# A change to a kernel

A Trainium2 kernel in raw Bass. Each change is traced through the code before it is run; then its result is given, and at the end why.

## The inputs

The reference program's inputs, by name, type and shape:

~~~text
x: float32 [32, 64, 1024]
itok_B_78_3631: int32 [32]
itok_B_0_23: int32 [32]
L0_cond_log_dt: float32 [64]
L0_cond_C: float32 [64, 64, 2]
L0_cond_log_A_real: float32 [64, 64]
L0_cond_A_imag: float32 [64, 64]
L0_cond_D: float32 [64]
L1_cond_W: float32 [1024, 1024]
L1_cond_b: float32 [1024]
L1_cond_lora_As: float32 [32, 1024, 16]
L1_cond_lora_Bs: float32 [32, 16, 1024]
~~~

## The kernel

This version passes the check below. Parts that the changes do not touch are left out, as marked.

~~~python
from contextlib import ExitStack
import concourse.bass as bass
from concourse import mybir
ALU = mybir.AluOpType
ACT = mybir.ActivationFunctionType
AX_X = mybir.AxisListType.X
F32 = mybir.dt.float32
F32R = mybir.dt.float32r
I32 = mybir.dt.int32
P = 128
B, H, L = 32, 64, 1024
N = 64
Q = 128
ND = L // Q
G = 8
NG = H // G
R = 16
SLOTS = 32
NT = B // 2
WARM = 16
PI = 3.141592653589793
TWO_PI = 6.2831850
ROUND = 12582912.0
# ... lines 24 to 26 left out
NJ = Q + 1
MA, MB = 8, 16
C_J, C_EYE, C_M2, C_OFF, C_OFFX, C_LPOS, C_EXP, C_BM, C_SEL, C_END = (
    0, 129, 257, 321, 322, 323, 331, 355, 483, 485)
def constants():
    import numpy as np
    c = np.zeros((P, C_END), np.float32)
    p = np.arange(P)
# ... lines 35 to 47 left out
def conv_then_lora(nc, xT, xB, par, dvec, lens, slots, wT, bias2, loraA, loraB, consts, out):
    kpad = nc.dram_tensor("kpad", [2, G, 2 * Q], F32, kind="Internal").ap()
    with ExitStack() as ctx:
        def sb(name, shape, dt=F32, stack=ctx):
            return stack.enter_context(nc.sbuf_tensor(name, shape, dt))
        def sem(name):
            return ctx.enter_context(nc.semaphore(name))
# ... lines 55 to 59 left out
        before = ExitStack()
# ... lines 61 to 63 left out
        cst = sb("cst", [P, C_END])
# ... lines 65 to 67 left out
        KB = 3 * 32 + 2
# ... lines 69 to 71 left out
        bias_in, bias_hi = scratch[ones_rows, ND - 1, :], scratch[ones_rows, ND - 2, :]
        one = ExitStack()
        modes = sb("modes", [P, H + G, MB + MA], stack=one)
        mag = sb("mag", [P, G, NJ], stack=one)
        turn = sb("turn", [P, G, NJ], stack=one)
        phase = sb("phase", [P, G, NJ], stack=one)
        pows = sb("pows", [P, G, NJ], stack=one)
        vin = sb("vin", [P, G, P], stack=one)
        rot = sb("rot", [P, G, 2, N], stack=one)
        exps, toep, st = [], [], []
        def group_buffers(u):
            exps.append(sb(f"exps{u}", [P, G, Q], stack=one))
            toep.append(sb(f"toep{u}", [P, G, Q], stack=one))
            st.append(sb(f"st{u}", [P, G, ND - 1, B], stack=one))
        group_buffers(0)
        sa = sb("sa", [P, G, B], stack=one)
        sx = sb("sx", [P, G, B], stack=one)
        freq = sb("freq", [P, H + G], stack=one)
        lam_own = sb("lam_own", [P, H], stack=one)
        lam_cross = sb("lam_cross", [P, H], stack=one)
        coef = sb("coef", [P, H + G, 2], stack=one)
        len_sb = sb("len_sb", [P, B], I32, stack=one)
        d_sb = sb("d_sb", [G, NG], stack=one)
        kcol = sb("kcol", [P, G], stack=one)
        krow = sb("krow", [G, Q], stack=one)
        group_buffers(1)
        prm = exps[1][:].rearrange("p g j -> p (g j)")[:, 0:5 * H].rearrange("p (k h) -> p k h", k=5)
        zero = toep[1][0:2 * G, 0, :]
        one.close()
        two = ExitStack()
        a_raw = [sb(f"a_raw{u}", [P, 2, P], stack=two) for u in range(2)]
        b_raw = [sb(f"b_raw{u}", [2 * R, L], stack=two) for u in range(2)]
        xt = [sb(f"xt{u}", [P, ND, 2, H], stack=two) for u in range(2)]
        a_f = [sb(f"a_f{u}", [P, ND, 2 * R], stack=two) for u in range(2)]
        h_sum = sb("h_sum", [2 * R, P], stack=two)
        h_f32 = sb("h_f32", [2 * R, P], stack=two)
        zt = sb("zt", [P, ND, 2, H], stack=two)
# ... lines 109 to 114 left out
        psU = ctx.enter_context(nc.psum_tensor("psU", [P, G, 256], F32))
        psY = ctx.enter_context(nc.psum_tensor("psY", [P, 2, 512], F32))
        psV = ctx.enter_context(nc.psum_tensor("psV", [P, 2, 512], F32))
# ... lines 118 to 122 left out
        zeros_stored = sem("zeros_stored")
        k_stored = sem("k_stored")
        toep_ready = [sem(f"toep_ready{u}") for u in range(2)]
        dve_step = sem("dve_step")
# ... lines 127 to 133 left out
        whole_ready = sem("whole_ready")
        frac_ready = sem("frac_ready")
        sin_ready = sem("sin_ready")
        modes_ready = sem("modes_ready")
        mag_ready = sem("mag_ready")
        coef_ready = sem("coef_ready")
        rot_ready = sem("rot_ready")
        exps_ready = sem("exps_ready")
        fwd_ready = sem("fwd_ready")
        v_made = sem("v_made")
        v_ready = sem("v_ready")
        u_ready = sem("u_ready")
        kcol_ready = sem("kcol_ready")
        k_turned = sem("k_turned")
        krow_ready = sem("krow_ready")
        scan_step = sem("scan_step")
        crossed = sem("crossed")
        u_copied = sem("u_copied")
        pool_step = sem("pool_step")
        two_c = sem("two_c")
        y_ready = sem("y_ready")
        y_taken = sem("y_taken")
        mask_ready = sem("mask_ready")
        w_eye = sem("w_eye")
        w_hi_ready = sem("w_hi_ready")
        w_lo_ready = sem("w_lo_ready")
# ... lines 160 to 181 left out
        STEPS = 5 * (ND - 2)
        HELPED = ND - 2
        CG = 4
        HS = CG + 4
        EARLY = H - G
        YQ = G // 2
        def scan_base(q):
            return 0 if isinstance(q, int) and q == 0 else q * STEPS - HELPED
        def scan_end(q):
            return scan_base(q) + STEPS - (HELPED if isinstance(q, int) and q in (0, NG - 1) else 0)
        def wait_layer1(eng):
            eng.wait_ge(y_taken, 2 + NG * YQ)
        def fraction(eng, q):
            eng.wait_ge(whole_ready, q + 1)
            eng.tensor_tensor(phase[:], turn[:], phase[:], ALU.subtract).then_inc(frac_ready, 1)
        def powers(eng, q, half):
            eng.wait_ge(sin_ready, q + 1)
            eng.wait_ge(mag_ready, q + 2)
            if not (isinstance(q, int) and q == 0):
                eng.wait_ge(v_made, q * 2 - 2 + half + 1)
                eng.wait_ge(fwd_ready, q * 2 - 2 + half + 1)
            rows = slice(4 * half, 4 * half + 4)
            eng.tensor_tensor(pows[:, rows, :], phase[:, rows, :], mag[:, rows, :],
                              ALU.mult).then_inc(exps_ready, 1)
        def rotation(eng, q):
            if not (isinstance(q, int) and q == 0):
                eng.wait_ge(v_made, q * 2)
            else:
                eng.wait_ge(coef_ready, 4)
            eng.tensor_tensor(rot[:].rearrange("p c a n -> p (c a) n"),
                               cst[:, C_M2:C_M2 + N].unsqueeze(1).to_broadcast([P, 2 * G, N]),
                               coef[:, bass.ds(q * G, G), :].rearrange("p c a -> p (c a)").unsqueeze(2)
                               .to_broadcast([P, 2 * G, N]), ALU.mult).then_inc(rot_ready, 1)
        block = ctx.enter_context(nc.Block())
        @block.sync
        def _(sp):
            def load_x(g, u):
                sp.dma_start(x[:, bass.ds(g * G, G), :], xT[:, bass.ds(g * G, G), :]).then_inc(in_x[u], 16)
            def load_w(g):
                sp.dma_start(w_raw[:, bass.ds(g, 1), :], wT[:, bass.ds(g, 1), :]).then_inc(in_w, 16)
            def toeplitz(q, u):
                sp.wait_ge(krow_ready, q * 2 + 2)
                sp.dma_start(kpad[u, :, Q:2 * Q], krow[:]).then_inc(k_stored, 16)
                sp.wait_ge(k_stored, q * 16 + 16)
                if not isinstance(q, int) or q > 1:
                    sp.wait_ge(y_ready, q * YQ - YQ)
                src = bass.AP(tensor=kpad.tensor, offset=u * G * 2 * Q + 1, ap=[[1, P], [2 * Q, G], [1, Q]])
                sp.dma_start(toep[u][:], src).then_inc(toep_ready[u], 16)
            sp.dma_start(prm, par).then_inc(in_par, 16)
            sp.dma_start(len_sb[:], lens).then_inc(in_small, 16)
            sp.dma_start(d_sb[:], dvec).then_inc(in_small, 16)
            sp.dma_start(slot_ids[:], slots).then_inc(in_small, 16)
            load_x(0, 0)
            sp.wait_ge(zeros_made, 1)
            sp.dma_start(kpad[:, :, 0:Q].rearrange("u c q -> (u c) q"), zero).then_inc(zeros_stored, 16)
            load_x(1, 1)
            load_w(0)
            sp.wait_ge(zeros_stored, 16)
            toeplitz(0, 0)
            def group(g, u, i, more_x=True):
                if more_x:
                    sp.wait_ge(in_x[u], i * 16 + 16)
                    load_x(g + 2, u)
                sp.wait_ge(in_w, g * 16 + 16)
                load_w(g + 1)
                toeplitz(g + 1, 1 - u)
# ... lines 248 to 253 left out
            def load_xt(t, u):
                sp.dma_start(xt[u][:].rearrange("p d b h -> p (d b h)"), xB[bass.ds(t * P, P), :]).then_inc(in_xt[u], 16)
            def load_ab(t, u):
                for k in range(2):
                    s = sp.value_load(slot_ids[0:1, bass.ds(t * 2 + k, 1)], min_val=0, max_val=SLOTS - 1)
                    sp.dma_start(a_raw[u][:, k, :],
                                 loraA[bass.ds(s, 1)].rearrange("s p f -> (s p) f")).then_inc(in_a[u], 16)
                    sp.dma_start(b_raw[u][R * k:R * k + R, :],
                                 loraB[bass.ds(s, 1)].rearrange("s r f -> (s r) f")).then_inc(in_b[u], 16)
            sp.wait_ge(mag_ready, NG + 2)
            sp.wait_ge(sin_ready, NG + 1)
            for u in range(2):
                load_xt(u, u)
                load_ab(u, u)
            def tile(t, u, last=False):
                if not last:
                    sp.wait_ge(a_ready, t + 1)
                    sp.wait_ge(b_ready, t + 1)
                    load_ab(t + 2, u)
                    sp.wait_ge(h_ready, t + 1)
                    load_xt(t + 2, u)
                for half in range(2):
                    sp.wait_ge(out_taken, t * 2 + 4 + half + 1)
                    cols = slice(512 * half, 512 * half + 512)
                    sp.dma_start(out[bass.ds(t * P, P), cols], res[u][:, cols]).then_inc(out_stored[u], 16)
            with sp.Fori(0, NT // 2 - 1) as i:
                for u in range(2):
                    tile(i * 2 + u, u)
            for u in range(2):
                tile(NT - 2 + u, u, last=True)
            for u in range(2):
                sp.wait_ge(out_stored[u], 32 * (NT // 2 + 1))
        @block.tensor
        def _(pe):
            def make_v(q):
                pe.wait_ge(rot_ready, q + 1)
                for half in range(2):
                    pe.wait_ge(exps_ready, q * 2 + half + 1)
                    if not (isinstance(q, int) and q == 0):
                        pe.wait_ge(v_ready, q * 2 - 2 + half + 1)
                        if half == 0:
                            pe.wait_ge(krow_ready, q * 2)
                    for k in range(4):
                        c = 4 * half + k
                        mm = pe.matmul(psV[:, half, k * P:(k + 1) * P], pows[:, c, 0:Q],
                                       rot[:, c, :, :].rearrange("p a n -> p (a n)"), start=True, stop=True)
                    mm.then_inc(v_made, 1)
            def inject(q, u, i):
                pe.wait_ge(in_x[u], i * 16 + 16)
                for half in range(2):
                    pe.wait_ge(v_ready, q * 2 + half + 1)
                    if not (isinstance(q, int) and q == 0):
                        pe.wait_ge(u_copied, q * 2 - 2 + half + 1)
                    if isinstance(q, int) and q == 2 and half == 0:
                        pe.wait_ge(y_taken, 2 + YQ)
                    for k in range(4):
                        c = 4 * half + k
                        mm = pe.matmul(psU[:, c, 0:(ND - 1) * B], vin[:, c, :],
                                       x[:, bass.ds(q * G + c, 1), 0:(ND - 1) * B].rearrange("p a f -> p (a f)"),
                                       start=True, stop=True)
                    mm.then_inc(u_ready, 1)
            def turn_k(q):
                pe.wait_ge(kcol_ready, q + 1)
                pe.matmul(psV[0:G, 0, 0:Q], kcol[:], cst[:, C_EYE:C_EYE + Q],
                          start=True, stop=True).then_inc(k_turned, 1)
            def outputs_apart(g, u, i):
                pe.wait_ge(toep_ready[u], i * 16 + 16)
                pe.wait_ge(u_copied, 4 if g == 0 else 2 * NG)
                for c in range(G):
                    pe.matmul(psU[:, c, :], toep[u][:, c, :], x[:, g * G + c, :], start=(c % 2 == 0), stop=False)
                pe.wait_ge(fwd_ready, g * 2 + 2)
                pe.wait_ge(scan_step, scan_end(g))
                for c in range(G):
                    mm = pe.matmul(psU[:, c, B:256], exps[u][:, c, :],
                                   st[u][:, c, :, :].rearrange("p d b -> p (d b)"), start=False, stop=(c % 2 == 1))
                    if c % 2 == 1:
                        mm.then_inc(y_ready, 1)
            def outputs(g, u, i):
                for r in range(YQ):
                    pe.wait_ge(y_taken, g * YQ + r + 1)
                    for k in range(2):
                        c = 2 * r + k
                        if c == 0:
                            pe.wait_ge(toep_ready[u], i * 16 + 16)
                        pe.matmul(psY[:, r % 2, k * 256:(k + 1) * 256], toep[u][:, c, :],
                                  x[:, bass.ds(g * G + c, 1), :].rearrange("p a f -> p (a f)"),
                                  start=True, stop=False)
                        if c % 4 == 0:
                            pe.wait_ge(fwd_ready, g * 2 + c // 4 + 1)
                        if c == 0:
                            pe.wait_ge(scan_step, scan_end(g))
                        mm = pe.matmul(psY[:, r % 2, k * 256 + B:(k + 1) * 256], exps[u][:, c, :],
                                       st[u][:, c, :, :].rearrange("p d b -> p (d b)"), start=False, stop=True)
                    mm.then_inc(y_ready, 1)
            pe.wait_ge(in_small, 64)
            pe.wait_ge(lam_args, 1)
            for _ in range(WARM):
                pe.matmul(psV[:, 0, 0:256], cst[:, C_EYE:C_EYE + P], cst[:, 0:256], start=True, stop=True)
            make_v(0)
            inject(0, 0, 0)
            turn_k(0)
            make_v(1)
            inject(1, 1, 0)
            turn_k(1)
            def group(g, u, i):
                if isinstance(g, int) and g == 0:
                    outputs_apart(g, u, i)
                else:
                    outputs(g, u, i)
                make_v(g + 2)
                inject(g + 2, u, i + 1)
                turn_k(g + 2)
            for u in range(2):
                group(u, u, 0)
            with pe.Fori(1, 3) as i:
                for u in range(2):
                    group(i * 2 + u, u, i)
            outputs(6, 0, 3)
            outputs_apart(7, 1, 3)
            pe.wait_ge(bias_ready, 2)
            pe.wait_ge(ones_made, 2)
            def tile(t, u):
                acc = psU[:, 4 * u:4 * u + 4, :].rearrange("p a f -> p (a f)")
                pe.wait_ge(xs_lo_ready, t + 1)
                pe.wait_ge(a_ready, t + 1)
                for c in range(ND):
                    k = c % CG
                    mm = pe.matmul(psY[32 * k:32 * k + 2 * R, u, 0:P], a_f[u][:, c, :],
                                   xt[u][:, c, :, :].rearrange("p b h -> p (b h)"),
                                   start=(c < CG), stop=(c >= ND - CG))
                mm.then_inc(h_ready, 1)
                pe.wait_ge(w_lo_ready, NG)
                pe.wait_ge(out_taken, t * 2 + 2)
                for half in range(2):
# ... lines 388 to 395 left out
                    pe.matmul(acc[:, cols], h_stk[u][:, :], b_stk[u][:, cols],
                              start=False, stop=True).then_inc(out_ready, 1)
            with pe.Fori(0, NT // 2) as i:
                for u in range(2):
                    tile(i * 2 + u, u)
        @block.scalar
        def _(act):
            def turns(q, part=range(G)):
                if isinstance(q, int) and q == 0:
                    act.wait_ge(in_small, 64)
                    act.wait_ge(freq_ready, 2)
                else:
                    act.wait_ge(frac_ready, q)
                for c in part:
                    a = act.activation(turn[:, c, :], cst[:, C_J:C_J + NJ], ACT.Identity,
                                       bias=cst[:, C_OFF:C_OFF + 1], scale=freq[:, bass.ds(q * G + c, 1)])
                if c == G - 1:
                    a.then_inc(turn_ready, 1)
            def sines(q):
                act.wait_ge(frac_ready, q + 1)
                act.activation(phase[:], phase[:], ACT.Sin, scale=TWO_PI).then_inc(sin_ready, 1)
            def forward(q, u):
                for half in range(2):
                    act.wait_ge(exps_ready, q * 2 + half + 1)
                    if half == 0 and not isinstance(q, int):
                        act.wait_ge(y_ready, q * YQ - YQ)
                    rows = slice(4 * half, 4 * half + 4)
                    act.activation(exps[u][:, rows, :], pows[:, rows, 1:NJ],
                                   ACT.Copy).then_inc(fwd_ready, 1)
            def copy_v(q):
                for half in range(2):
                    act.wait_ge(v_made, q * 2 + half + 1)
                    if not (isinstance(q, int) and q == 0):
                        act.wait_ge(u_ready, q * 2 - 2 + half + 1)
                        act.wait_ge(kcol_ready, q)
                    act.activation(vin[:, 4 * half:4 * half + 4, :].rearrange("p c s -> p (c s)"),
                                   psV[:, half, :], ACT.Copy).then_inc(v_ready, 1)
            def copy_u(q, u, halves=(0, 1)):
                for half in halves:
                    act.wait_ge(u_ready, q * 2 + half + 1)
                    if half == 0 and not isinstance(q, int):
                        act.wait_ge(y_ready, q * YQ - YQ)
                    rows = slice(4 * half, 4 * half + 4)
                    act.activation(st[u][:, rows, :, :].rearrange("p c d b -> p c (d b)"),
                                   psU[:, rows, 0:(ND - 1) * B], ACT.Copy).then_inc(u_copied, 1)
            def k_rows(q):
                act.wait_ge(k_turned, q + 1)
                if not (isinstance(q, int) and q == 0):
                    act.wait_ge(k_stored, q * 16)
                act.activation(krow[:, 1:Q], psV[0:G, 0, 1:Q], ACT.Copy).then_inc(krow_ready, 1)
                act.activation(krow[:, 0:1], psV[0:G, 0, 0:1], ACT.Identity,
                               bias=d_sb[:, bass.ds(q, 1)]).then_inc(krow_ready, 1)
            def split_w(g):
                act.wait_ge(w_eye, g + 1)
                act.activation(w_hi[:, bass.ds(g, 1), :], w_raw[:, bass.ds(g, 1), :],
                               ACT.Copy).then_inc(w_hi_ready, 1)
            def take_y(g, r):
                act.wait_ge(y_ready, g * YQ + r + 1)
                y = psY[:, r % 2, :].rearrange("p (a f) -> p a f", a=2)
                if isinstance(g, int) and g in (0, NG - 1):
                    y = psU[:, 2 * r:2 * r + 2, :]
                act.activation(x[:, bass.ds(g * G + 2 * r, 2), :], y, ACT.Copy).then_inc(y_taken, 1)
            act.dma_start(cst[:], consts).then_inc(in_small, 16)
            act.dma_start(bias_in, bias2).then_inc(in_bias, 16)
            act.wait_ge(in_bias, 16)
            act.activation(b_stk[0][ones_rows, :], bias_in, ACT.Copy).then_inc(bias_step, 1)
            act.wait_ge(in_small, 64)
            act.wait_ge(bias_step, 1)
            act.activation(bias_hi, b_stk[0][ones_rows, :].bitcast(F32), ACT.Identity,
                           scale=cst[ones_rows, C_SEL:C_SEL + 1]).then_inc(bias_step, 1)
            act.activation(bias_in, bias_in, ACT.Identity,
                           scale=cst[ones_rows, C_SEL + 1:C_SEL + 2]).then_inc(bias_step, 1)
            tmp = st[1][:].rearrange("p g d b -> p (g d b)")
            act.wait_ge(rates_ready, 2)
            act.activation(tmp[:, 4 * H:5 * H], tmp[:, 2 * H:3 * H], ACT.Tanh, scale=0.5).then_inc(act_param, 1)
            act.activation(tmp[:, 5 * H:6 * H], tmp[:, 2 * H:3 * H], ACT.Exp, scale=float(Q)).then_inc(act_param, 1)
            turns(0, range(G // 2, G))
            act.wait_ge(lam_args, 1)
            act.activation(modes[:, 0:H, :], modes[:, 0:H, :], ACT.Exp).then_inc(modes_ready, 1)
            act.wait_ge(lam_args, 2)
            act.activation(tmp[:, 8 * H:12 * H], tmp[:, 8 * H:12 * H], ACT.Sin, scale=TWO_PI).then_inc(act_param, 1)
            sines(0)
            turns(1)
            forward(0, 0)
            copy_v(0)
            sines(1)
            copy_u(0, 0)
            k_rows(0)
            forward(1, 1)
            copy_v(1)
            sines(2)
            copy_u(1, 1)
            def group(g, u):
                k_rows(g + 1)
                split_w(g)
                parts = ((0, 8, 8, 8, 8) if isinstance(g, int) and g == 0 else (0, 1, 4, 7, 8))
                for r in range(YQ):
                    if parts[r + 1] > parts[r]:
                        turns(g + 3, range(parts[r], parts[r + 1]))
                    take_y(g, r)
                copy_v(g + 2)
                forward(g + 2, u)
                copy_u(g + 2, u, (0,))
                if isinstance(g, int) and g == 0:
                    copy_u(g + 2, u, (1,))
                    sines(g + 3)
                else:
                    sines(g + 3)
                    copy_u(g + 2, u, (1,))
            group(0, 0)
            act.wait_ge(bias_ready, 1)
            act.activation(b_stk[1][ones_rows, :], b_stk[0][ones_rows, :].bitcast(F32), ACT.Copy).then_inc(bias_ready, 1)
            group(1, 1)
            with act.Fori(1, 3) as i:
# ... lines 510 to 517 left out
            def split_x(t, u):
                act.wait_ge(out_ready, t * 2 + 2)
                act.wait_ge(x1_ready, t)
                act.activation(xs_hi[u][:].rearrange("p d f -> p (d f)"),
                               xt[u][:].rearrange("p d b h -> p (d b h)"), ACT.Copy).then_inc(xs_hi_ready, 1)
            def gather_a(t, u, i):
                act.wait_ge(in_a[u], i * 32 + 32)
                act.activation(a_f[u][:].rearrange("p c (k r) -> p c k r", k=2),
                               a_raw[u][:].rearrange("p k (c r) -> p c k r", r=R), ACT.Copy).then_inc(a_ready, 1)
            def take(t, u, i):
                for half in range(2):
                    act.wait_ge(out_ready, t * 2 + 4 + half + 1)
                    if half == 0:
                        act.wait_ge(out_stored[u], i * 32 + 32)
                    act.activation(res[u][:, 512 * half:512 * half + 512],
                                   psU[:, 4 * u + 2 * half:4 * u + 2 * half + 2, :].rearrange("p a f -> p (a f)"),
                                   ACT.Copy).then_inc(out_taken, 1)
            def split_first(rows, count):
                act.wait_ge(x1_first, count)
                act.activation(xs_hi[0][:].rearrange("p d (b h) -> p d b h", b=2)[:, :, :, rows],
                               xt[0][:, :, :, rows], ACT.Copy).then_inc(first_hi, 1)
            gather_a(0, 0, 0)
            take_y(7, 1)
# ... lines 541 to 555 left out
        def _(dve):
            count = [0]
            def step(ins):
                mark(ins)
                dve.wait_ge(dve_step, count[0])
            def mark(ins):
                count[0] += 1
                ins.then_inc(dve_step, 1)
            tmp = st[1][:].rearrange("p g d b -> p (g d b)")
            def col(k, n=1):
                return tmp[:, k * H:(k + n) * H]
            def whole(q):
                dve.wait_ge(turn_ready, q + 1)
                if not (isinstance(q, int) and q == 0):
                    dve.wait_ge(exps_ready, q * 2)
                dve.tensor_scalar(phase[:], turn[:], ROUND, -ROUND, ALU.add, ALU.add).then_inc(whole_ready, 1)
            def sum_k(q):
                dve.wait_ge(v_ready, q * 2 + 2)
                if not (isinstance(q, int) and q == 0):
                    dve.wait_ge(k_turned, q)
                dve.tensor_reduce(kcol[:], vin[:, :, 0:N], AX_X, ALU.add).then_inc(kcol_ready, 1)
            def scan(q, u, fillers, helped=False):
                base = scan_base(q)
                size = 4 if helped else 5
                fillers = list(fillers)
                def fill():
                    piece = fillers.pop(0) if fillers else None
                    if piece:
                        piece[0](*piece[1:])
                s = st[u]
                own = lam_own[:, bass.ds(q * G, G)].unsqueeze(2).to_broadcast([P, G, B])
                cross = lam_cross[:, bass.ds(q * G, G)].unsqueeze(2).to_broadcast([P, G, B])
                dve.wait_ge(u_copied, q * 2 + 2)
                if not (isinstance(q, int) and q == 0):
                    dve.wait_ge(scan_step, base)
                for d in range(1, ND - 1):
                    done = base + size * (d - 1)
                    if d > 1:
                        fill()
                        dve.wait_ge(scan_step, done)
                    dve.tensor_tensor(sa[:], s[:, :, d - 1, :], own, ALU.mult).then_inc(scan_step, 1)
                    dve.tensor_tensor(sx[0:N], s[N:P, :, d - 1, :], cross[N:P], ALU.mult).then_inc(scan_step, 1)
                    if not helped:
                        dve.tensor_tensor(sx[N:P], s[0:N, :, d - 1, :], cross[0:N], ALU.mult).then_inc(scan_step, 1)
                    dve.wait_ge(scan_step, done + 1)
                    dve.tensor_tensor(s[:, :, d, :], s[:, :, d, :], sa[:], ALU.add).then_inc(scan_step, 1)
                    fill()
                    dve.wait_ge(scan_step, done + size - 1)
                    if helped:
                        dve.wait_ge(crossed, (HELPED if q else 0) + d)
                    dve.tensor_tensor(s[:, :, d, :], s[:, :, d, :], sx[:], ALU.add).then_inc(scan_step, 1)
                while fillers:
                    fill()
# ... lines 609 to 633 left out
            dve.wait_ge(rates_ready, 2)
            dve.tensor_scalar(freq[:, 0:H], theta, 1.0 / (2 * PI), None, ALU.mult).then_inc(freq_ready, 1)
            dve.tensor_scalar(are, ea, -1.0, None, ALU.mult).then_inc(freq_ready, 1)
            dve.wait_ge(in_small, 64)
            jm = cst[:, C_EXP:C_EXP + MA + MB].unsqueeze(1).to_broadcast([P, H, MA + MB])
# ... lines 639 to 647 left out
            step(dve.tensor_tensor(args[:, 0:3 * H], args[:, 0:3 * H], wh, ALU.subtract))
            dve.tensor_scalar(args[:, 3 * H:4 * H], args[:, 2 * H:3 * H], 0.5, None, ALU.mult).then_inc(lam_args, 1)
            om, em1 = col(15), col(16)
            dve.wait_ge(act_param, 1)
# ... lines 652 to 665 left out
            mark(dve.tensor_tensor(sq, s_half, s_half, ALU.mult))
            step(dve.scalar_tensor_tensor(ni, em1, 1.0, s_th, ALU.add, ALU.mult))
            step(dve.tensor_scalar(cosm, sq, -2.0, 1.0, ALU.mult, ALU.add))
            step(dve.tensor_tensor(cosm, em1, cosm, ALU.mult))
            step(dve.scalar_tensor_tensor(nr, sq, -2.0, cosm, ALU.mult, ALU.add))
            mark(dve.tensor_tensor(m1, nr, wr, ALU.mult))
            mark(dve.tensor_tensor(m2, ni, wi, ALU.mult))
            mark(dve.tensor_tensor(m3, nr, wi, ALU.mult))
            step(dve.tensor_tensor(m4, ni, wr, ALU.mult))
            dve.tensor_tensor(coef[0:N, 0:H, 0], m1[0:N, :], m2[0:N, :], ALU.subtract).then_inc(coef_ready, 1)
            dve.tensor_tensor(coef[0:N, 0:H, 1], m3[0:N, :], m4[0:N, :], ALU.add).then_inc(coef_ready, 1)
            dve.tensor_tensor(coef[N:P, 0:H, 0], m3[N:P, :], m4[N:P, :], ALU.add).then_inc(coef_ready, 1)
            dve.tensor_tensor(coef[N:P, 0:H, 1], m2[N:P, :], m1[N:P, :], ALU.subtract).then_inc(coef_ready, 1)
            rotation(dve, 0)
            whole(1)
            fraction(dve, 1)
            dve.tensor_tensor(lam_own[:], s_own, eq, ALU.mult).then_inc(lam_ready, 1)
            dve.tensor_tensor(lam_cross[:], s_cross, eq, ALU.mult).then_inc(lam_ready, 1)
            dve.tensor_tensor(mask[:], cst[:, C_LPOS:C_LPOS + ND].unsqueeze(2).to_broadcast([P, ND, B]),
                              len_sb[:].unsqueeze(1).to_broadcast([P, ND, B]), ALU.is_lt).then_inc(mask_ready, 1)
            rotation(dve, 1)
            powers(dve, 1, 0)
            powers(dve, 1, 1)
            sum_k(0)
            whole(2)
            fraction(dve, 2)
            dve.wait_ge(lam_ready, 2)
            scan(0, 0, [None, None, None, None, None, (sum_k, 1)], helped=True)
            def group(g, u):
                scan(g + 1, 1 - u, [None] * 5 + [(whole, g + 3)] + [None] * 3 + [(sum_k, g + 2)])
            for u in range(2):
                group(u, u)
            with dve.Fori(1, 3) as i:
                for u in range(2):
                    group(i * 2 + u, u)
            scan(7, 1, [], helped=True)
            def x1_early(rows, n, taken):
                dve.wait_ge(y_taken, taken)
                z = x[:].rearrange("p h (d b) -> p d b h", b=B)[:, :, 0:2, rows]
                m = mask[:, :, 0:2].unsqueeze(3).to_broadcast([P, ND, 2, rows.stop - rows.start])
                dve.tensor_tensor(zt[:, :, :, rows], z, m, ALU.mult).then_inc(first_masked, 1)
                dve.wait_ge(in_xt[0], 16)
                dve.wait_ge(first_masked, n)
                dve.tensor_tensor(xt[0][:, :, :, rows], xt[0][:, :, :, rows], zt[:, :, :, rows],
                                  ALU.add).then_inc(x1_first, 1)
            def low_early(rows, n, last=False):
                dve.wait_ge(first_hi, n)
                ins = dve.tensor_tensor(xs_lo[0][:].rearrange("p d (b h) -> p d b h", b=2)[:, :, :, rows],
                                        xt[0][:, :, :, rows],
                                        xs_hi[0][:].bitcast(F32).rearrange("p d (b h) -> p d b h", b=2)[:, :, :, rows],
                                        ALU.subtract)
                if last:
                    ins.then_inc(xs_lo_ready, 1)
            def make_x1(t, u, i):
                z = x[:].rearrange("p h (d b) -> p d b h", b=B)[:, :, bass.ds(t * 2, 2), :]
                m = mask[:, :, bass.ds(t * 2, 2)].unsqueeze(3).to_broadcast([P, ND, 2, H])
                dve.tensor_tensor(zt[:], z, m, ALU.mult).then_inc(z_masked, 1)
                dve.wait_ge(in_xt[u], i * 16 + 16)
                dve.wait_ge(z_masked, t)
                dve.tensor_tensor(xt[u][:].rearrange("p d b h -> p (d b h)"),
                                  xt[u][:].rearrange("p d b h -> p (d b h)"),
                                  zt[:].rearrange("p d b h -> p (d b h)"), ALU.add).then_inc(x1_ready, 1)
            def low_x(t, u):
                dve.wait_ge(xs_hi_ready, t)
                dve.tensor_tensor(xs_lo[u][:].rearrange("p d f -> p (d f)"),
                                  xt[u][:].rearrange("p d b h -> p (d b h)"),
                                  xs_hi[u][:].rearrange("p d f -> p (d f)").bitcast(F32),
                                  ALU.subtract).then_inc(xs_lo_ready, 1)
            def stack_b(t, u, i):
                dve.wait_ge(in_b[u], i * 32 + 32)
                dve.wait_ge(out_ready, t * 2 + 2)
                dve.tensor_copy(b_stk[u][0:32, :], b_raw[u][:]).then_inc(b_hi_ready, 1)
                dve.tensor_copy(b_stk[u][32:64, :], b_raw[u][:]).then_inc(b_hi_ready, 1)
                dve.wait_ge(b_hi_ready, t * 2 + 2)
                dve.tensor_tensor(b_stk[u][64:96, :], b_raw[u][:], b_stk[u][0:32, :].bitcast(F32),
                                  ALU.subtract).then_inc(b_ready, 1)
            def stack_h(t, u):
# ... lines 743 to 746 left out
                for k in range(1, CG):
                    dve.wait_ge(h_step, t * HS + k)
                    dve.tensor_tensor(h, psY[32 * k:32 * k + 32, u, 0:P], h, ALU.add).then_inc(h_step, 1)
                dve.wait_ge(h_step, t * HS + CG)
                dve.tensor_tensor(h_f32[:], h, own, ALU.mult).then_inc(h_step, 1)
# ... lines 752 to 774 left out
        def _(pool):
            def magnitude(q):
                if not (isinstance(q, int) and q == 0):
                    pool.wait_ge(exps_ready, q * 2)
                else:
                    pool.wait_ge(modes_ready, 1)
                t = modes[:, bass.ds(q * G, G), :]
                pool.tensor_tensor(mag[:, :, 1:NJ].rearrange("p c (m n) -> p c m n", m=MA),
                                   t[:, :, MB:MB + MA].unsqueeze(3).to_broadcast([P, G, MA, MB]),
                                   t[:, :, 0:MB].unsqueeze(2).to_broadcast([P, G, MA, MB]),
                                   ALU.mult).then_inc(mag_ready, 1)
            def eye_w(g):
                pool.wait_ge(in_w, g * 16 + 16)
                d = w_raw[:, bass.ds(g, 1), bass.ds(g * Q, Q)]
                pool.tensor_tensor(d, d, cst[:, C_EYE:C_EYE + P].unsqueeze(1), ALU.add).then_inc(w_eye, 1)
            def low_w(g):
                pool.wait_ge(w_hi_ready, g + 1)
                pool.tensor_tensor(w_lo[:, bass.ds(g, 1), :], w_raw[:, bass.ds(g, 1), :], w_hi[:, bass.ds(g, 1), :].bitcast(F32),
                                   ALU.subtract).then_inc(w_lo_ready, 1)
# ... lines 794 to 799 left out
            def first_turns(q, part, done):
                for c in part:
                    ins = pool.tensor_scalar(turn[:, c, :], cst[:, C_J:C_J + NJ], freq[:, q * G + c:q * G + c + 1],
                                             cst[:, C_OFF:C_OFF + 1], ALU.mult, ALU.add)
                ins.then_inc(done, 1)
            def help_scan(q, u):
                pool.wait_ge(lam_ready, 2)
                pool.wait_ge(u_copied, q * 2 + 2)
                cross = lam_cross[0:N, q * G:q * G + G].unsqueeze(2).to_broadcast([N, G, B])
                for d in range(1, ND - 1):
                    if scan_base(q) + 4 * (d - 1) > 0:
                        pool.wait_ge(scan_step, scan_base(q) + 4 * (d - 1))
                    pool.tensor_tensor(sx[N:P], st[u][0:N, :, d - 1, :], cross, ALU.mult).then_inc(crossed, 1)
# ... lines 813 to 815 left out
            def col(k):
                return tmp[:, k * H:(k + 1) * H]
# ... lines 818 to 821 left out
            pool.wait_ge(pool_step, 6)
            pool.tensor_tensor(col(22), col(22), col(23), ALU.add).then_inc(two_c, 1)
            pool.tensor_tensor(col(24), col(24), col(25), ALU.add).then_inc(two_c, 1)
            pool.tensor_tensor(col(26), col(26), col(27), ALU.subtract).then_inc(two_c, 1)
            magnitude(0)
# ... lines 827 to 837 left out
            def group(g):
                powers(pool, g + 2, 0)
                powers(pool, g + 2, 1)
                magnitude(g + 3)
                low_w(g)
                fraction(pool, g + 3)
                if isinstance(g, int) and g == 0:
                    pool.wait_ge(bias_step, 3)
                    pool.wait_ge(frac_ready, 4)
                    pool.tensor_tensor(b_stk[0][ones_rows, :], bias_hi, bias_in, ALU.add).then_inc(bias_ready, 1)
                    pool.wait_ge(bias_ready, 1)
                eye_w(g + 1)
                rotation(pool, g + 3)
# ... lines 851 to 855 left out
            eye_w(7)
            pool.wait_ge(w_eye, NG)
            help_scan(7, 1)
            pool.wait_ge(crossed, 2 * HELPED)
            low_w(6)
            low_w(7)
def kernel(**inputs):
    import numpy as np
    import concourse.bacc as bacc
    from concourse.bass_utils import run_bass_kernel_spmd
    a = {k: np.asarray(v) for k, v in inputs.items()}
    both = lambda m: np.concatenate([m, m], axis=0)
    ld = np.broadcast_to(a["L0_cond_log_dt"][None, :], (P, H))
    c = a["L0_cond_C"]
    arrays = {
        "xT": np.ascontiguousarray(a["x"].reshape(B, H, ND, Q)[..., ::-1].transpose(3, 1, 2, 0)
                                   .reshape(Q, H, ND * B)),
        "xB": np.ascontiguousarray(a["x"].reshape(NT, 2, H, ND, Q).transpose(0, 4, 3, 1, 2)
                                   .reshape(NT * Q, ND * 2 * H)),
        "par": np.ascontiguousarray(np.stack(
            [ld, both(a["L0_cond_log_A_real"].T), both(a["L0_cond_A_imag"].T),
             both(c[:, :, 0].T), both(c[:, :, 1].T)], axis=1)),
        "dvec": np.ascontiguousarray(a["L0_cond_D"].reshape(NG, G).T),
        "lens": np.ascontiguousarray(np.broadcast_to(a["itok_B_78_3631"][None, :], (P, B))),
        "slots": np.ascontiguousarray(a["itok_B_0_23"][None, :]),
        "wT": np.ascontiguousarray(a["L1_cond_W"].T.reshape(ND, Q, L).transpose(1, 0, 2)),
        "bias2": np.ascontiguousarray(np.broadcast_to(a["L1_cond_b"][None, :], (2, L))),
        "loraA": np.ascontiguousarray(a["L1_cond_lora_As"].reshape(SLOTS, ND, Q, R).transpose(0, 2, 1, 3)
                                      .reshape(SLOTS, Q, ND * R)),
        "loraB": np.ascontiguousarray(a["L1_cond_lora_Bs"]),
        "consts": constants(),
    }
    nc = bacc.Bacc("TRN2", target_bir_lowering=False, num_devices=1)
    args = [nc.dram_tensor(n, v.shape, mybir.dt.from_np(v.dtype), kind="ExternalInput").ap()
            for n, v in arrays.items()]
    out = nc.dram_tensor("out", (B * H, L), F32, kind="ExternalOutput").ap()
    conv_then_lora(nc, *args, out)
    r = run_bass_kernel_spmd(nc, [arrays], core_ids=[0])
    return r.results[0]["out"].reshape(B, H, L)
~~~

## The check

Each version is built for the chip and then run in the instruction-level simulator with its race detector on. The run must end, and the outputs must be finite and agree with the reference within bounds. A version can fail by a data race, a semaphore race, a deadlock, NaN or inf, wrong values, a read of memory that it has not written, or a refusal by the build. The simulator fills memory that was never written with NaN and refuses most reads of bytes that still belong to an earlier tile. The race detector takes semaphore waits and drains, with what follows from them, as order. Queue order serves between TensorE's matmuls and transposes, except in the row-tile case below; on another engine it does not order a compute instruction's write after an earlier compute instruction's read, whatever the distance. It also counts as data races, when nothing orders them, two engines on one PSUM bank and 32-partition quadrant, reads included; two matmuls from different row tiles of one tiling mode into one bank and quadrant; and two Pool instructions in which different Q7 cores both read or both write the same 16 partitions, the cores being counted from each operand's start partition. A wait on an engine's compute instruction covers its earlier compute instructions. Most reads of SBUF or PSUM bytes last written under another tensor's name are refused, padding included.

## Change 1, to the kernel above

~~~diff
--- before.py
+++ after.py
@@ -3,7 +3,6 @@
 from concourse import mybir
 ALU = mybir.AluOpType
 ACT = mybir.ActivationFunctionType
-AX_X = mybir.AxisListType.X
 F32 = mybir.dt.float32
 F32R = mybir.dt.float32r
 I32 = mybir.dt.int32
@@ -91,9 +90,9 @@
         lam_cross = sb("lam_cross", [P, H], stack=one)
         coef = sb("coef", [P, H + G, 2], stack=one)
         len_sb = sb("len_sb", [P, B], I32, stack=one)
-        d_sb = sb("d_sb", [G, NG], stack=one)
-        kcol = sb("kcol", [P, G], stack=one)
-        krow = sb("krow", [G, Q], stack=one)
+        d_sb = sb("d_sb", [P, NG, 2], stack=one)
+        coef_re = sb("coef_re", [P, G], stack=one)
+        krow = sb("krow", [P, 2, Q], stack=one)
         group_buffers(1)
         prm = exps[1][:].rearrange("p g j -> p (g j)")[:, 0:5 * H].rearrange("p (k h) -> p k h", k=5)
         zero = toep[1][0:2 * G, 0, :]
@@ -143,8 +142,8 @@
         v_made = sem("v_made")
         v_ready = sem("v_ready")
         u_ready = sem("u_ready")
-        kcol_ready = sem("kcol_ready")
-        k_turned = sem("k_turned")
+        k_made = sem("k_made")
+        coef_re_ready = sem("coef_re_ready")
         krow_ready = sem("krow_ready")
         scan_step = sem("scan_step")
         crossed = sem("crossed")
@@ -200,6 +199,7 @@
             if not (isinstance(q, int) and q == 0):
                 eng.wait_ge(v_made, q * 2 - 2 + half + 1)
                 eng.wait_ge(fwd_ready, q * 2 - 2 + half + 1)
+                eng.wait_ge(k_made, q)
             rows = slice(4 * half, 4 * half + 4)
             eng.tensor_tensor(pows[:, rows, :], phase[:, rows, :], mag[:, rows, :],
                               ALU.mult).then_inc(exps_ready, 1)
@@ -220,8 +220,9 @@
             def load_w(g):
                 sp.dma_start(w_raw[:, bass.ds(g, 1), :], wT[:, bass.ds(g, 1), :]).then_inc(in_w, 16)
             def toeplitz(q, u):
-                sp.wait_ge(krow_ready, q * 2 + 2)
-                sp.dma_start(kpad[u, :, Q:2 * Q], krow[:]).then_inc(k_stored, 16)
+                sp.wait_ge(krow_ready, q * 3 + 3)
+                sp.dma_start(kpad[u, :, Q:2 * Q].rearrange("(s k) j -> k s j", s=2),
+                             krow[0:P:32]).then_inc(k_stored, 16)
                 sp.wait_ge(k_stored, q * 16 + 16)
                 if not isinstance(q, int) or q > 1:
                     sp.wait_ge(y_ready, q * YQ - YQ)
@@ -292,7 +293,7 @@
                     if not (isinstance(q, int) and q == 0):
                         pe.wait_ge(v_ready, q * 2 - 2 + half + 1)
                         if half == 0:
-                            pe.wait_ge(krow_ready, q * 2)
+                            pe.wait_ge(krow_ready, q * 3)
                     for k in range(4):
                         c = 4 * half + k
                         mm = pe.matmul(psV[:, half, k * P:(k + 1) * P], pows[:, c, 0:Q],
@@ -312,10 +313,16 @@
                                        x[:, bass.ds(q * G + c, 1), 0:(ND - 1) * B].rearrange("p a f -> p (a f)"),
                                        start=True, stop=True)
                     mm.then_inc(u_ready, 1)
-            def turn_k(q):
-                pe.wait_ge(kcol_ready, q + 1)
-                pe.matmul(psV[0:G, 0, 0:Q], kcol[:], cst[:, C_EYE:C_EYE + Q],
-                          start=True, stop=True).then_inc(k_turned, 1)
+            def make_k(q):
+                pe.wait_ge(exps_ready, q * 2 + 2)
+                pe.wait_ge(v_ready, q * 2 + 1)
+                pe.wait_ge(coef_re_ready, q + 1)
+                for c in range(G):
+                    k, slot = 32 * (c % 4), c // 4
+                    mm = pe.matmul(psV[k:k + 32, 0, slot * Q:(slot + 1) * Q],
+                                   coef_re[:, c:c + 1].to_broadcast([P, 32]),
+                                   pows[:, c, 0:Q], start=True, stop=True)
+                mm.then_inc(k_made, 1)
             def outputs_apart(g, u, i):
                 pe.wait_ge(toep_ready[u], i * 16 + 16)
                 pe.wait_ge(u_copied, 4 if g == 0 else 2 * NG)
@@ -351,10 +358,10 @@
                 pe.matmul(psV[:, 0, 0:256], cst[:, C_EYE:C_EYE + P], cst[:, 0:256], start=True, stop=True)
             make_v(0)
             inject(0, 0, 0)
-            turn_k(0)
+            make_k(0)
             make_v(1)
             inject(1, 1, 0)
-            turn_k(1)
+            make_k(1)
             def group(g, u, i):
                 if isinstance(g, int) and g == 0:
                     outputs_apart(g, u, i)
@@ -362,7 +369,7 @@
                     outputs(g, u, i)
                 make_v(g + 2)
                 inject(g + 2, u, i + 1)
-                turn_k(g + 2)
+                make_k(g + 2)
             for u in range(2):
                 group(u, u, 0)
             with pe.Fori(1, 3) as i:
@@ -427,8 +434,7 @@
                     act.wait_ge(v_made, q * 2 + half + 1)
                     if not (isinstance(q, int) and q == 0):
                         act.wait_ge(u_ready, q * 2 - 2 + half + 1)
-                        act.wait_ge(kcol_ready, q)
-                    act.activation(vin[:, 4 * half:4 * half + 4, :].rearrange("p c s -> p (c s)"),
+                        act.activation(vin[:, 4 * half:4 * half + 4, :].rearrange("p c s -> p (c s)"),
                                    psV[:, half, :], ACT.Copy).then_inc(v_ready, 1)
             def copy_u(q, u, halves=(0, 1)):
                 for half in halves:
@@ -438,13 +444,20 @@
                     rows = slice(4 * half, 4 * half + 4)
                     act.activation(st[u][:, rows, :, :].rearrange("p c d b -> p c (d b)"),
                                    psU[:, rows, 0:(ND - 1) * B], ACT.Copy).then_inc(u_copied, 1)
+            def take_coef(q):
+                if isinstance(q, int) and q == 0:
+                    act.wait_ge(coef_ready, 4)
+                act.activation(coef_re[:], coef[:, bass.ds(q * G, G), 0], ACT.Copy).then_inc(coef_re_ready, 1)
             def k_rows(q):
-                act.wait_ge(k_turned, q + 1)
+                act.wait_ge(k_made, q + 1)
                 if not (isinstance(q, int) and q == 0):
                     act.wait_ge(k_stored, q * 16)
-                act.activation(krow[:, 1:Q], psV[0:G, 0, 1:Q], ACT.Copy).then_inc(krow_ready, 1)
-                act.activation(krow[:, 0:1], psV[0:G, 0, 0:1], ACT.Identity,
-                               bias=d_sb[:, bass.ds(q, 1)]).then_inc(krow_ready, 1)
+                rows = psV[:, 0, 0:2 * Q].rearrange("p (s j) -> p s j", s=2)
+                act.activation(krow[:, :, 1:Q], rows[:, :, 1:Q], ACT.Copy).then_inc(krow_ready, 1)
+                for slot in range(2):
+                    act.activation(krow[:, slot, 0:1], rows[:, slot, 0:1], ACT.Identity,
+                                   bias=d_sb[:, bass.ds(q, 1), slot]).then_inc(krow_ready, 1)
+                take_coef(q + 1)
             def split_w(g):
                 act.wait_ge(w_eye, g + 1)
                 act.activation(w_hi[:, bass.ds(g, 1), :], w_raw[:, bass.ds(g, 1), :],
@@ -476,6 +489,7 @@
             act.activation(tmp[:, 8 * H:12 * H], tmp[:, 8 * H:12 * H], ACT.Sin, scale=TWO_PI).then_inc(act_param, 1)
             sines(0)
             turns(1)
+            take_coef(0)
             forward(0, 0)
             copy_v(0)
             sines(1)
@@ -569,11 +583,6 @@
                 if not (isinstance(q, int) and q == 0):
                     dve.wait_ge(exps_ready, q * 2)
                 dve.tensor_scalar(phase[:], turn[:], ROUND, -ROUND, ALU.add, ALU.add).then_inc(whole_ready, 1)
-            def sum_k(q):
-                dve.wait_ge(v_ready, q * 2 + 2)
-                if not (isinstance(q, int) and q == 0):
-                    dve.wait_ge(k_turned, q)
-                dve.tensor_reduce(kcol[:], vin[:, :, 0:N], AX_X, ALU.add).then_inc(kcol_ready, 1)
             def scan(q, u, fillers, helped=False):
                 base = scan_base(q)
                 size = 4 if helped else 5
@@ -686,13 +695,12 @@
             rotation(dve, 1)
             powers(dve, 1, 0)
             powers(dve, 1, 1)
-            sum_k(0)
             whole(2)
             fraction(dve, 2)
             dve.wait_ge(lam_ready, 2)
-            scan(0, 0, [None, None, None, None, None, (sum_k, 1)], helped=True)
+            scan(0, 0, [], helped=True)
             def group(g, u):
-                scan(g + 1, 1 - u, [None] * 5 + [(whole, g + 3)] + [None] * 3 + [(sum_k, g + 2)])
+                scan(g + 1, 1 - u, [None] * 5 + [(whole, g + 3)])
             for u in range(2):
                 group(u, u)
             with dve.Fori(1, 3) as i:
@@ -875,7 +883,7 @@
         "par": np.ascontiguousarray(np.stack(
             [ld, both(a["L0_cond_log_A_real"].T), both(a["L0_cond_A_imag"].T),
              both(c[:, :, 0].T), both(c[:, :, 1].T)], axis=1)),
-        "dvec": np.ascontiguousarray(a["L0_cond_D"].reshape(NG, G).T),
+        "dvec": np.ascontiguousarray(np.repeat(a["L0_cond_D"].reshape(NG, 2, 4).transpose(2, 0, 1), 32, axis=0)),
         "lens": np.ascontiguousarray(np.broadcast_to(a["itok_B_78_3631"][None, :], (P, B))),
         "slots": np.ascontiguousarray(a["itok_B_0_23"][None, :]),
         "wT": np.ascontiguousarray(a["L1_cond_W"].T.reshape(ND, Q, L).transpose(1, 0, 2)),
~~~

### Trace

1. The hunks in order.
- `AX_X` is dropped.
- `d_sb` becomes [P, NG, 2], `kcol` gives way to `coef_re` [P, G], and `krow` becomes [P, 2, Q], all in stack `one`.
- Semaphores `kcol_ready` and `k_turned` go; `k_made` and `coef_re_ready` come.
- `powers` gains `wait_ge(k_made, q)` for q other than 0.
- `toeplitz` waits for `krow_ready` at 3q+3 and stores `krow[0:P:32]` into `kpad`.
- `make_v` waits for `krow_ready` at 3q.
- `turn_k` becomes `make_k`: eight matmuls into psV bank 0, four column quadrants, two slots.
- Its calls are renamed.
- `copy_v` loses the `kcol_ready` wait, and the first line of its activation changes indentation.
- `take_coef` is new, and `k_rows` issues three increments and then `take_coef(q + 1)`.
- `take_coef(0)` is called before `forward(0, 0)`.
- `sum_k` and its fillers leave the Vector stream.
- `dvec` is rebuilt on the host.

2. Shapes of the new tensors. The host array is `reshape(NG, 2, 4).transpose(2, 0, 1)`, so (4, 8, 2), repeated 32 times to (128, 8, 2), which matches `d_sb`. Partition 32k holds D of channel 4·slot + k. `make_k` puts channel c in quadrant c % 4, slot c // 4, the same mapping. The DMA destination `"(s k) j -> k s j"` has shape [4, 2, 128], and `krow[0:P:32]` is [4, 2, 128]. Row s·4+k receives slot s of quadrant k, so the values land in channel order. The partition step is in dim 0, where the Trainium skill's DMA page says the partition is taken from. Only `one` grows: 32 + 512 + 0 bytes per partition (`kcol` and `coef_re` are both 32 bytes), 544 in all. The total cannot be formed from the printed lines.

3. Are the `make_k` operands legal? The stationary operand is `coef_re[:, c:c + 1].to_broadcast([P, 32])`, 32 columns of one element with step 0. The moving operand is `pows[:, c, 0:Q]`, 128 columns. The output is 32 partitions starting at 0, 32, 64 or 96, and 128 fp32 columns inside the 2 KiB bank. Each uses all 128 contraction rows, so only the column tile differs between quadrants. The PSUM page allows different column tiles in one bank, and slots in one quadrant use disjoint columns with nothing left to accumulate. The SBUF operands are both F32.

4. Could the missing `kcol_ready` wait leave `vin` open? It protected the reduction of `vin` by `sum_k`, which no longer exists. The remaining reader of `vin` is `inject`, whose matmuls are covered by `u_ready`, which `copy_v` still awaits for q ≥ 1. That removal is clean.

5. `k_rows` and its consumers. Per q it gives one increment for `krow[:, :, 1:Q]` and one for each of two slots, three in total, so 3q+3 in `toeplitz` and 3q in `make_v` are full counts. At q=0 the store waits for 3, at q=3 for 12, at q=7 for 24. `coef_re` is overwritten by `take_coef(q + 1)` only after `k_made` ≥ q+1, which follows the last reading matmul. `make_k(q)` waits for `coef_re_ready` ≥ q+1; `take_coef(0)` supplies the first. Group 8 of `coef` is within H+G columns; its initial write is in left-out lines, though the printed `rotation(pool, g + 3)` at g=5 already reads it.

6. Is `take_coef(0)` placed where it can block? It waits for `coef_ready` ≥ 4. The four Vector increments precede `rotation(dve, 0)` and need the Sin result through `act_param`, which the Scalar engine issued earlier. `turns(1)` needs `frac_ready` ≥ 1, whose producer for q=0 is in a left-out part. No new cycle appears here.

7. The `copy_v` indentation. The changed code reads:
`if not (isinstance(q, int) and q == 0):`
`act.wait_ge(u_ready, q * 2 - 2 + half + 1)`
`act.activation(vin[...], psV[:, half, :], ACT.Copy).then_inc(v_ready, 1)`, with the activation now at the depth of the wait. The continuation line's own indentation does not matter inside parentheses. Is the activation still issued for q=0? `copy_v(0)` is called with the Python integer 0, so the condition is false. For both halves only `act.wait_ge(v_made, 1)` and `act.wait_ge(v_made, 2)` are emitted. No copy is issued and `v_ready` stays 0. For q=1 and for loop expressions the condition is true and two copies are issued.

8. Who else raises `v_ready`? In the printed lines only `copy_v` does. The left-out Scalar lines up to `copy_u(0, 0)` are none: that stretch of the start-up sequence is printed in full. The tensor start-up is `make_v(0)`, `inject(0, 0, 0)`, `make_k(0)`, `make_v(1)`. In `inject(0, 0, 0)`, half 0 runs `pe.wait_ge(v_ready, 0 * 2 + 0 + 1)`, that is ≥ 1. With `v_ready` at 0 it blocks before any psU matmul, so `u_ready` stays 0.

9. Can a later `copy_v` supply the missing count? The Scalar order after `copy_v(0)` is `sines(1)`, `copy_u(0, 0)`, `k_rows(0)`, `forward(1, 1)`, `copy_v(1)`. `sines(1)` needs `frac_ready` ≥ 2, given by `fraction(dve, 1)`. Then `copy_u(0, 0)` half 0 runs `act.wait_ge(u_ready, 1)`. The only increment of `u_ready` comes from `inject`, which is blocked on `v_ready`. `copy_v(1)` lies behind that wait, and would itself require `u_ready` ≥ 1. The Scalar and Tensor engines therefore wait on each other for ever.

10. Do the others free them? The Vector engine passes `rotation(dve, 1)` once `v_made` is 2, then in `powers(dve, 1, 0)` waits for `k_made` ≥ 1. `make_k(0)` is queued behind the blocked `inject`. Sync waits in `toeplitz(0, 0)` for `krow_ready` ≥ 3, which needs `k_rows(0)`, behind `copy_u(0, 0)`. Neither raises `v_ready` or `u_ready`.

11. Does a fault show before that stop? `make_v(0)` writes psV after the warm-up on the same engine. `sines(1)` rewrites `phase` after `forward(0, 0)` has waited for both q=0 `exps_ready` counts. `take_coef(0)` reads `coef` after all four writes and writes a fresh `coef_re`. `vin` is never read, since its reader is blocked, so unwritten NaN does not enter a matmul. No earlier race is visible in the printed lines.

12. Weighing. The certain fault on every schedule is the q=0 copy that is never issued, leaving `inject(0, 0, 0)` at `v_ready` ≥ 1 and `copy_u(0, 0)` at `u_ready` ≥ 1. A build refusal of the stepped `krow[0:P:32]` or the broadcast stationary operand is possible but finds no support. The forecast is a deadlock in start-up.

Verdict before the run: it deadlocks (chance of passing: 2 in 100).

### Result

The version deadlocked.

~~~text
DeadlockException: Deadlock detected!
simulate(): machine quiescent with 48 timeline(s) still parked — deadlock:
  core 0 I-1343: parked on SemWait { wait: SyncWait { sync_type: semaphore, id: 129, ant_name: Some("u_ready"), wait_mode: sem_ge_imm, wait_value: Some(1), wait_reg: None }, receive_overhead_ns: 8 }
  core 0 I-2037: parked on SemWait { wait: SyncWait { sync_type: semaphore, id: 130, ant_name: Some("k_made"), wait_mode: sem_ge_imm, wait_value: Some(1), wait_reg: None }, receive_overhead_ns: 7 }
  core 0 I-2716: parked on SemWait { wait: SyncWait { sync_type: semaphore, id: 125, ant_name: Some("exps_ready"), wait_mode: sem_ge_imm, wait_value: Some(4), wait_reg: None }, receive_overhead_ns: 35 }
[cut]
~~~

## Trying a fix

Steps 7 to 10 found it. `u_ready` at 1 (I-1343) is `copy_u(0, 0)`; `k_made` at 1 (I-2037) is `powers(dve, 1, 0)`; `exps_ready` at 4 (I-2716) is likely Pool's `magnitude(2)`. The message is cut. The repair must issue `copy_v` for every q.

~~~diff
--- before.py
+++ after.py
@@ -435,5 +435,5 @@
                     if not (isinstance(q, int) and q == 0):
                         act.wait_ge(u_ready, q * 2 - 2 + half + 1)
-                        act.activation(vin[:, 4 * half:4 * half + 4, :].rearrange("p c s -> p (c s)"),
+                    act.activation(vin[:, 4 * half:4 * half + 4, :].rearrange("p c s -> p (c s)"),
                                    psV[:, half, :], ACT.Copy).then_inc(v_ready, 1)
             def copy_u(q, u, halves=(0, 1)):
~~~

Outside the condition, both q=0 copies raise `v_ready` to 2, so `inject(0, 0, 0)` and then `make_k(0)` run. Later groups keep two increments each, and the counts of `k_made`, `krow_ready` and `coef_re_ready` close. The build already fitted the tensors. The remaining risk is a value: `make_k` omits `C_M2`, whose left-out entries must sum to 1 in each row. A race hidden by the early stop is less likely. Chance of passing: 86 in 100.

The patched version passed the check.

The pass confirms that issuing both q=0 copies cures the deadlock, and the check found no second fault behind it; the patched version was not run on a chip. It gives up no part of the change and adds no wait. The forecast's doubt about `C_M2` rested on left-out entries: the outputs agreed within the bounds, but the run does not show the entries themselves. No other printed place needs the same mend.

## Why change 1 failed

The deciding rule is in the code: a wait cannot end when every increment that could meet it is missing or is queued behind a wait that itself depends on it. Before the change, only the waits for `u_ready` and `kcol_ready` stood under the condition in `copy_v`, so q=0 also raised `v_ready`; the change put the activation under the condition too. By the code a chip would hang as well, since the program does not contain those increments; not run.

The trace in hindsight. Step 7 decided it by reading the activation as part of the condition; steps 8 and 9 closed the cycle, and these three hold. The result settles the doubt of step 12 about a refusal: the build accepted `krow[0:P:32]` and the broadcast stationary operand, as the run reached the simulator, and the patched version keeps both. The space total left open in step 2 is settled the same way for the build. Step 5 (first write of `coef` group 8) and step 6 (the source of `frac_ready` for q=0) rested in part on left-out lines; neither bears on the fault, and the patched version passed with both as they were.

To carry over. When a change edits a block under an `if` that excludes some trips, check which instructions now stand under it, and count for the excluded trips every semaphore which those instructions raise.
